# A change to a kernel

A Trainium2 kernel in raw Bass. Each change is traced through the code before it is run; then its result is given, and at the end why.

## The inputs

From the reference program:

~~~python
kernel_name = 'mk_xattn_ffn_d4_seqx_r8_385ab8'
~~~

The reference program's inputs, by name, type and shape:

~~~text
x: float32 [4, 512, 128]
ctx_1024: float32 [4, 32, 128]
mask_BxSxS2_ik1: int32 [4, 512, 32]
mask_BxS2_bk0: bool [4, 32]
L0_xattn_Wq: float32 [128, 128]
L0_xattn_bq: float32 [128]
L0_xattn_Wk: float32 [128, 128]
L0_xattn_bk: float32 [128]
L0_xattn_Wv: float32 [128, 128]
L0_xattn_bv: float32 [128]
L0_xattn_Wo: float32 [128, 128]
L0_xattn_bo: float32 [128]
L0_ffn_w_router: float32 [8, 128]
L0_ffn_w_gate: float32 [256, 128]
L0_ffn_w_down: float32 [8, 128, 256]
L1_xattn_Wq: float32 [128, 128]
L1_xattn_bq: float32 [128]
L1_xattn_Wk: float32 [128, 128]
L1_xattn_bk: float32 [128]
L1_xattn_Wv: float32 [128, 128]
L1_xattn_bv: float32 [128]
L1_ffn_Wg: float32 [128, 8]
L1_ffn_Ws1: float32 [128, 256]
L1_ffn_Ws3: float32 [128, 256]
L1_ffn_Ws2: float32 [256, 128]
L1_ffn_We1: float32 [8, 128, 256]
L1_ffn_We3: float32 [8, 128, 256]
L1_ffn_We2: float32 [8, 256, 128]
L2_xattn_q_w: float32 [128, 128]
L2_xattn_q_b: float32 [128]
L2_xattn_kv_w: float32 [128, 256]
L2_xattn_kv_b: float32 [256]
L2_xattn_proj_w: float32 [128, 128]
L2_xattn_proj_b: float32 [128]
L2_ffn_ln1_g: float32 [128]
L2_ffn_ln1_b: float32 [128]
L2_ffn_w1: float32 [512, 128]
L2_ffn_b1: float32 [512]
L2_ffn_ln2_g: float32 [512]
L2_ffn_ln2_b: float32 [512]
L2_ffn_w2: float32 [128, 512]
L2_ffn_b2: float32 [128]
L3_xattn_w_q: float32 [128, 128]
L3_xattn_b_q: float32 [128]
L3_xattn_w_k: float32 [128, 128]
L3_xattn_b_k: float32 [128]
L3_xattn_w_v: float32 [128, 128]
L3_xattn_b_v: float32 [128]
L3_xattn_w_o: float32 [128, 128]
L3_xattn_b_o: float32 [128]
L3_ffn_Wg: float32 [128, 12]
L3_ffn_Wup: float32 [12, 128, 512]
L3_ffn_bup: float32 [12, 512]
L3_ffn_Wdown: float32 [12, 512, 128]
L3_ffn_bdown: float32 [12, 128]
~~~

## The kernel

This version passes the check below. Parts that the changes do not touch are left out, as marked.

~~~python
import concourse.bass as bass
import numpy as np
from concourse import mybir
from contextlib import ExitStack
F32 = mybir.dt.float32
F16 = mybir.dt.float16
BF16 = mybir.dt.bfloat16
I32 = mybir.dt.int32
U32 = mybir.dt.uint32
U8 = mybir.dt.uint8
ALU = mybir.AluOpType
ACT = mybir.ActivationFunctionType
AX = mybir.AxisListType.X
P = 128
BATCHES, SEQ, KEYS = 4, 512, 32
TILES = SEQ // P
NTILES = BATCHES * TILES
HEADS, DEPTH = 16, 8
QUADS = 4
VCOLS = 36
E0, E1, E3 = 8, 8, 12
# ... lines 22 to 27 stand in the diff
MAGIC = float(0x5F3759DF)
W_GATE = 0
W_DOWN0 = W_GATE + 256
W_1 = W_DOWN0 + 2 * E0 * P
W_3 = W_1 + S1 * 256
W_2 = W_3 + S1 * 256
W_UP = W_2 + S1 * 256
W_DOWN3 = W_UP + E3 * 512
W_COLS = W_DOWN3 + E3 * 512
PIECE = 384
PIECES = W_COLS // PIECE
PIECES_L0 = -(-W_1 // PIECE)
PIECES_L1 = -(-W_UP // PIECE)
Q, K, V, O = 0, 1, 2, 3
ATT_AT = {0: 0, 1: 4, 2: 7, 3: 11}
C_BQ = {0: 0, 1: 2, 2: 4, 3: 6}
C_BK = {0: 1, 1: 3, 2: 5, 3: 7}
C_G1, C_B1, C_G2, C_B2, C_BUP = 8, 9, 10, 14, 18
C_COLS = C_BUP + 4 * E3
R_BV = {0: 0, 1: 128, 2: 256, 3: 384}
R_COLS = 512
B_O = {0: 0, 2: 128, 3: 256}
B_2, B_1 = 384, 512
B_COLS = 1024
K_ID, K_TRI, K_HEAD, K_QUAD, K_IOTA = 0, 128, 256, 272, 276
K_COLS = K_IOTA + 12
STAGES = 8
LN_COUNT = 16
class Chain:
    def __init__(self, eng, sem, per, rnd):
        self.eng, self.sem, self.per, self.rnd, self.at = eng, sem, per, rnd, 0
    def then(self, ins, between=None):
        self.at += 1
        ins.then_inc(self.sem, 1)
        if between:
            between()
        self.eng.wait_ge(self.sem, self.rnd * self.per + self.at)
    def done(self):
        assert self.at == self.per, (self.at, self.per)
def bcast(ap, axis, count):
    shape = list(ap.shape)
    shape.insert(axis, count)
    return ap.unsqueeze(axis).to_broadcast(shape)
def build(nc, x, ctx, attw, cols, rows, biases, router, moe_w, mlp_w, bdown, mask1, mask2, consts, out):
    stack = ExitStack()
    with stack:
        def sb(name, shape, dt=F32):
            return stack.enter_context(nc.sbuf_tensor(name, shape, dt))
        def sem(name):
            return stack.enter_context(nc.semaphore(name))
        def sems(prefix, *names):
            return {n: sem(f"{prefix}_{n}") for n in names}
        X = sb("X", [P, NTILES, P])
        ctxT = sb("ctxT", [P, BATCHES, QUADS, KEYS])
        aw = sb("aw", [P, 15, P])
        col = sb("col", [P, C_COLS])
        row = sb("row", [P, R_COLS])
        bias16 = sb("bias16", [1, 2, B_COLS], F16)
        wr = sb("wr", [P, E0 + E1 + E3])
        raw = [sb(f"raw{i}", [P, PIECE]) for i in range(2)]
        scaled = [sb(f"scaled{i}", [P, PIECE]) for i in range(2)]
        scale64 = sb("scale64", [P, 1])
        WH = sb("WH", [P, W_COLS], F16)
        WL = sb("WL", [P, W_COLS], F16)
        mw = sb("mw", [P, 2, 512])
        bd = sb("bd", [E3, P])
# ... lines 94 to 101 left out
        ones16 = sb("ones16", [P, P], F16)
        ones = sb("ones", [P, P])
        onesb = sb("onesb", [1, P], BF16)
        m2b = sb("m2b", [1, BATCHES, HEADS, KEYS], BF16)
        kT = sb("kT", [P, 4, BATCHES, KEYS])
        kbd02 = sb("kbd02", [P, BATCHES, HEADS, KEYS])
        kbd = {0: kbd02, 2: kbd02, 3: sb("kbd3", [P, BATCHES, HEADS, KEYS])}
        vbd = {l: sb(f"vbd{l}", [P, BATCHES, QUADS, VCOLS]) for l in (0, 2, 3)}
        v1 = sb("v1", [KEYS, BATCHES, P])
        xn = sb("xn", [P, TILES, P])
        xnT = sb("xnT", [P, SEQ])
        xh = sb("xh", [P, BATCHES, SEQ], F16)
        xl = sb("xl", [P, BATCHES, SEQ], F16)
        qT = sb("qT", [P, SEQ])
        big = sb("big", [P, 2, 4, SEQ])
        sub = [big[:, 0, j, :].rearrange("p (h k) -> p h k", k=KEYS) for j in range(2)]
        prob = [big[:, 0, 2 + j, :] for j in range(2)]
        probT = [big[:, 1, j, :].rearrange("p (c t) -> p c t", t=P) for j in range(2)]
        hh = sb("hh", [P, 2, 4, SEQ], F16)
        hl = sb("hl", [P, 2, 4, SEQ], F16)
        mx = sb("mx", [P, 2, HEADS])
        rinv = sb("rinv", [P, QUADS, 4])
        o = sb("o", [P, TILES, P])
        vrep = o
        oT = sb("oT", [P, SEQ])
        cwT = oT[0:E3, :]
        p1T = oT[0:KEYS, :]
        norm_x, norm_h = ({"stats": sb(f"stats_{i}", [P, TILES, 6]), "mean": sb(f"mean_{i}", [P, TILES]),
                           "var": sb(f"var_{i}", [P, TILES]), "rstd": sb(f"rstd_{i}", [P, TILES]),
                           "tmp": sb(f"tmp_{i}", [P, TILES])} for i in "xh")
        gate = sb("gate", [P, TILES, 12])
        logit3 = sb("logit3", [P, TILES, 12])
        gexp = sb("gexp", [P, TILES, 12])
        gtmp = sb("gtmp", [P, TILES, 12])
        pick = sb("pick", [P, TILES, 12])
        top = sb("top", [P, TILES, 8])
        topi = sb("topi", [P, TILES, 8], U32)
        gsum = sb("gsum", [P, TILES])
        gden = sb("gden", [P, TILES])
        gmax = sb("gmax", [P, TILES])
        mask16 = sb("mask16", [P, TILES, E0], F16)
        before = sb("before", [P, TILES + 1, E0], F16)
        cw = sb("cw", [P, TILES, 12])
        acc = o
        bias32 = big[0:1, 1, 2:4, :].rearrange("p a b -> p (a b)")
        inv1 = mx[:, 0, 0:TILES]
        allow, penal, s1a, s1b = (big[:, 1, 2, i * P:(i + 1) * P].rearrange("p (t k) -> p t k", k=KEYS)
                                  for i in range(4))
        qsum = sb("qsum", [P, 2])
        qs = sb("qs", [P, 4, 2])
        wq = mw
        pb = [stack.enter_context(nc.psum_tensor(f"pb{i}", [P, 512], F32)) for i in range(8)]
        hl_f = [hl[:, j, 0:2, :].bitcast(F32).rearrange("p a b -> p (a b)").rearrange("p (c t) -> p c t", t=P)
                for j in range(2)]
        ld = sems("ld", "first", "x0", "rows", "x", "att", "small", "const", "mlp", "m1", "m2", "bd", "stored")
        ld_w = [sem(f"ld_w{i}") for i in range(2)]
        w = sems("w", "raw_used")
        pre = sems("pre", "bias", "kT_mm", "kT", "v_mm", "v", "const", "kbd", "vbd", "dve", "abs", "abs_mm", "quant")
        shared = ("ln", "xn", "xT_mm", "xT", "q_mm", "q", "scores", "subbed", "exped", "pT_mm", "pT", "av",
                  "dve", "x")
        many = ("dve2", "normed", "oT_mm", "oT", "proj")
        heads_sems = sems("heads", *shared, *many)
        A = {0: heads_sems, 1: sems("single", *shared), 2: heads_sems, 3: heads_sems}
        ROUND0 = {0: 0, 1: 0, 2: BATCHES, 3: 2 * BATCHES}
        common = ("ln", "xn", "xT_mm", "xT", "xh", "xl", "route_mm", "diff", "gexp", "dve", "cw", "up", "act", "hh",
                  "split", "down", "acc", "x")
        own = {0: ("masks", "count_mm"), 1: ("prod",), 3: ("cwT_mm", "cwT", "bias_mm", "bias")}
        F = {l: sems(f"f{l}", *common, *own[l]) for l in (0, 1, 3)}
        M = sems("m", "ln", "xn", "ln2", "xn2", "xT_mm", "xT", "up", "gelu", "dve", "n", "nT_mm", "nT", "down", "x")
        block = stack.enter_context(nc.Block())
        XADD = {"a0": (A[0]["x"], 1, 0), "f0": (F[0]["x"], 1, 0), "a1": (A[1]["x"], 1, 0), "f1": (F[1]["x"], 1, 0),
                "a2": (A[2]["x"], 1, ROUND0[2]), "f2": (M["x"], 1, 0), "a3": (A[3]["x"], 1, ROUND0[3]),
                "f3": (F[3]["x"], 1, 0)}
        SET = {"a0": (A[0], 0), "f0": (F[0], 0), "a1": (A[1], 0), "f1": (F[1], 0), "a2": (A[2], ROUND0[2]),
               "f2": (M, 0), "a3": (A[3], ROUND0[3]), "f3": (F[3], 0)}
        NEXT = {"a0": "f0", "f0": "a1", "a1": "f1", "f1": "a2", "a2": "f2", "f2": "a3", "a3": "f3", "f3": None}
        def following(stage, b, more):
            return (stage, b + 1) if more else (NEXT[stage], 0)
        ORDER = ["a0", "f0", "a1", "f1", "a2", "f2", "a3", "f3"]
        def stage_wait(eng, stage, b):
            n = ORDER.index(stage)
            if n == 0:
                eng.wait_ge(ld["x"], 16)
            else:
                s, k, done = XADD[ORDER[n - 1]]
                eng.wait_ge(s, (b + 1) * k + done)
        def last_stage_wait(eng, b):
            s, k, done = XADD[ORDER[STAGES - 1]]
            eng.wait_ge(s, (b + 1) * k + done)
        def place(e):
            return (0, AT_LAST) if e == S1 - 1 else (e % 2, 0)
        @block.sync
        def _(sp):
            xt = x.rearrange("(t p) d -> p t d", p=P)
            sp.dma_start(ctxT[:, :, :, :], ctx).then_inc(ld["first"], 16)
            sp.dma_start(aw[:, 0:4, :], attw[:, 0:4, :]).then_inc(ld["first"], 16)
            sp.dma_start(X[:, 0:TILES, :], xt[:, 0:TILES, :]).then_inc(ld["x0"], 16)
            sp.dma_start(col[:, :], cols).then_inc(ld["first"], 16)
            sp.dma_start(kc[:, :], consts).then_inc(ld["const"], 16)
            sp.dma_start(row[:, :], rows.to_broadcast([P, R_COLS])).then_inc(ld["rows"], 16)
            sp.dma_start(aw[:, 4:15, :], attw[:, 4:15, :]).then_inc(ld["att"], 16)
            sp.dma_start(bias32, biases).then_inc(ld["rows"], 16)
            sp.dma_start(X[:, TILES:NTILES, :], xt[:, TILES:NTILES, :]).then_inc(ld["x"], 16)
            sp.dma_start(wr[:, :], router).then_inc(ld["small"], 16)
            for n in range(PIECES):
                if n >= 2:
                    sp.wait_ge(w["raw_used"], n - 1)
                if n == PIECES_L0:
                    sp.dma_start(mw[:, :, :], mlp_w).then_inc(ld["mlp"], 16)
                    sp.dma_start(m1[:, :, :], mask1.rearrange("(t p) k -> p t k", p=P)).then_inc(ld["m1"], 16)
                    sp.dma_start(m2[:, :, :], mask2).then_inc(ld["m2"], 16)
                    sp.dma_start(bd[:, :], bdown).then_inc(ld["bd"], 16)
                sp.dma_start(raw[n % 2][:, :], moe_w[:, n * PIECE:(n + 1) * PIECE]).then_inc(ld_w[n % 2], 16)
            for b in range(BATCHES):
                last_stage_wait(sp, b)
                sp.dma_start(out[b * SEQ:(b + 1) * SEQ, :].rearrange("(t p) d -> p t d", p=P),
                             X[:, b * TILES:(b + 1) * TILES, :]).then_inc(ld["stored"], 16)
            sp.wait_ge(ld["stored"], 16 * BATCHES)
        @block.gpsimd
        def _(pool):
            nc.gpsimd.memset(ones[:, :], 1.0).then_inc(pre["const"], 1)
            nc.gpsimd.memset(ones16[:, :], 1.0).then_inc(pre["const"], 1)
            nc.gpsimd.memset(onesb[:, :], 1.0).then_inc(pre["const"], 1)
            pool.wait_ge(ld["const"], 16)
            nc.gpsimd.tensor_copy(tri16[:, :], kc[:, K_TRI:K_TRI + P]).then_inc(pre["const"], 1)
            nc.gpsimd.memset(before[:, 0, :], 0.0).then_inc(pre["const"], 1)
            nc.gpsimd.memset(scale64[:, :], WSCALE).then_inc(pre["const"], 1)
            pool.wait_ge(pre["const"], 6)
            def keys_apart(l):
                pool.wait_ge(pre["kT"], l + 1)
                for b in range(BATCHES):
                    ins = nc.gpsimd.tensor_tensor(kbd[l][:, b, :, :], bcast(kT[:, l, b, :], 1, HEADS),
# ... lines 234 to 252 left out
            with pool.Fori(0, BATCHES) as b:
                for e in range(S1):
                    j, at = place(e)
                    pool.wait_ge(s["hh"], 2 * (S1 * b + e) + 2)
                    nc.gpsimd.tensor_tensor(hl[:, j, at:at + 2, :], big[:, j, at:at + 2, :], hh[:, j, at:at + 2, :],
                                            ALU.subtract).then_inc(s["split"], 1)
        @block.scalar
        def _(act):
            A_ = nc.scalar.activation
            act.wait_ge(ld["first"], 48)
            def key_copy(l):
                act.wait_ge(pre["kT_mm"], l + 1)
                A_(kT[:, l, :, :], pb[l % 2][:, 0:P].rearrange("p (b k) -> p b k", k=KEYS), ACT.Identity,
                   bias=col[:, C_BK[l]:C_BK[l] + 1]).then_inc(pre["kT"], 1)
# ... lines 267 to 274 left out
            def query(stage, b):
                if stage is not None and stage[0] == "a":
# ... lines 277 to 279 left out
                    A_(qT[:, :], pb[6][:, :], ACT.Identity, bias=col[:, C_BQ[l]:C_BQ[l] + 1]).then_inc(s["q"], 1)
# ... lines 281 to 334 left out
                    if not left:
                        route_exp(1, 0)
                with act.Fori(0, BATCHES - 2) as b:
                    body(b, 2)
                body(BATCHES - 2, 1)
                body(BATCHES - 1, 0)
            def route_exp(l, b):
                s = F[l]
                if l == 1:
                    act.wait_ge(s["route_mm"], b + 1)
                    A_(gexp[:, :, 0:E1], pb[6][:, 0:TILES * E1].rearrange("p (t e) -> p t e", e=E1), ACT.Exp,
                       scale=-1.0).then_inc(s["gexp"], 1)
                else:
                    n = E0 if l == 0 else E3
                    act.wait_ge(s["diff"], b + 1)
                    A_(gexp[:, :, 0:n], gate[:, :, 0:n], ACT.Exp).then_inc(s["gexp"], 1)
            def moe0():
                s = F[0]
                def hidden(b, first=False):
                    for c in range(2):
                        act.wait_ge(s["up"], 2 * b + c + 1)
                        A_(big[:, 0, c, :], pb[c][:, :], ACT.Silu, scale=1.0 / WSCALE).then_inc(s["act"], 1)
                    act.wait_ge(s["act"], 2 * b + 2)
                    if not first:
                        act.wait_ge(s["down"], TILES * b)
                    A_(hh[:, 0, 0:2, :], big[:, 0, 0:2, :], ACT.Copy).then_inc(s["hh"], 1)
                def body(b, more):
                    turned(*following("f0", b, more))
                    query(*following("f0", b, more))
                    if more:
                        route_exp(0, b + 1)
                        hidden(b + 1)
                hidden(0, first=True)
                with act.Fori(0, BATCHES - 1) as b:
                    body(b, True)
                body(BATCHES - 1, False)
            def moe1():
                s = F[1]
                def hidden(b, e, j, at=0):
                    g = S1 * b + e
                    for c in range(2):
                        act.wait_ge(s["up"], 4 * g + 2 * c + 1)
                        A_(big[:, j, at + c, :], pb[c][:, :], ACT.Silu, scale=1.0 / WSCALE).then_inc(s["act"], 1)
                    for c in range(2):
                        act.wait_ge(s["prod"], 2 * g + c + 1)
                        A_(hh[:, j, at + c, :], big[:, j, at + c, :], ACT.Copy).then_inc(s["hh"], 1)
                def pair(b, p, at=0):
                    hidden(b, 2 * p + 1, 1)
                    hidden(b, 2 * p + 2, 0, at)
                def body(b, more):
                    with act.Fori(0, 2) as p:
                        pair(b, p)
                    turned(*following("f1", b, more))
                    pair(b, 2)
                    query(*following("f1", b, more))
                    if more:
                        route_exp(1, b + 1)
                    pair(b, 3, AT_LAST)
                    if more:
                        hidden(b + 1, 0, 0)
                hidden(0, 0, 0)
                with act.Fori(0, BATCHES - 1) as b:
                    body(b, True)
# ... lines 398 to 410 stand in the diff
                def copy_cwT(b):
                    act.wait_ge(s["cwT_mm"], b + 1)
                    A_(cwT[:, :], pb[7][0:E3, :], ACT.Copy).then_inc(s["cwT"], 1)
                def pair(b, p):
                    hidden(b, 2 * p + 1, 1)
                    hidden(b, 2 * p + 2, 0)
                def body(b, more):
                    with act.Fori(0, 2) as p:
                        pair(b, p)
                    if more:
                        turned("f3", b + 1)
                    with act.Fori(2, 4) as p:
# ... lines 423 to 435 stand in the diff
            def mlp():
                s = M
                def prep(b):
                    act.wait_ge(s["xT_mm"], b + 1)
                    A_(xnT[:, :], pb[6][:, :], ACT.Identity, scale=col[:, C_G1:C_G1 + 1],
                       bias=col[:, C_B1:C_B1 + 1]).then_inc(s["xT"], 1)
                def gelu(b, t, first=False):
                    act.wait_ge(s["up"], TILES * b + t + 1)
                    if not first:
                        act.wait_ge(s["n"], TILES * (b - 1) + t + 1)
                    A_(big[:, 1, t, :], pb[t][:, :], ACT.Gelu).then_inc(s["gelu"], 1)
                def affine(b, t):
                    act.wait_ge(s["nT_mm"], TILES * b + t + 1)
                    if t >= 2:
                        act.wait_ge(s["down"], TILES * b + t - 1)
                    for c in range(4):
                        ins = A_(hl_f[t % 2][:, c, :], pb[4 + t % 2][:, c * P:(c + 1) * P], ACT.Identity,
                                 scale=col[:, C_G2 + c:C_G2 + c + 1], bias=col[:, C_B2 + c:C_B2 + c + 1])
                    ins.then_inc(s["nT"], 1)
                def body(b, left):
                    if left == 0:
                        query("a3", 0)
                    if left:
                        for t in range(TILES):
                            gelu(b + 1, t)
                    for t in range(TILES):
                        affine(b, t)
                    if left > 1:
                        prep(b + 2)
                    elif left:
                        turned("a3", 0)
                prep(0)
                for t in range(TILES):
                    gelu(0, t, first=True)
                prep(1)
                with act.Fori(0, BATCHES - 2) as b:
                    body(b, 2)
                body(BATCHES - 2, 1)
                body(BATCHES - 1, 0)
            for n, stage in enumerate((lambda: heads(0), moe0, single, moe1, lambda: heads(2), mlp,
                                       lambda: heads(3), moe3)):
                if n < STAGES:
                    stage()
        @block.tensor
        def _(pe):
            mm = nc.tensor.matmul
            def pairs(dst, stat, mov, start, stop):
                (sh, sl), (mh, ml) = stat, mov
                mm(dst, sh, mh, start=start, stop=False)
                mm(dst, sl, mh, start=False, stop=False)
                return mm(dst, sh, ml, start=False, stop=stop)
            pe.wait_ge(ld["first"], 48)
            def keys(l):
                if l == 1:
                    pe.wait_ge(ld["att"], 16)
                if l >= 2:
                    pe.wait_ge(pre["kT"], l - 1)
                mm(pb[l % 2][:, 0:P], aw[:, ATT_AT[l] + K, :], ctxT[:, :, 0, :], start=True, stop=True)\
                    .then_inc(pre["kT_mm"], 1)
            def vals(l):
                if l >= 2:
                    pe.wait_ge(pre["v"], l - 1)
                for b in range(BATCHES):
# ... lines 499 to 516 left out
            def first_product(stage, b):
# ... lines 518 to 525 left out
                n, at = ((E0, 0), (E1, E0), None, (E3, E0 + E1))[l]
# ... lines 527 to 533 left out
            def heads(l):
# ... lines 535 to 616 left out
                if l == 0:
                    pe.wait_ge(pre["vbd"], 1)
                    pe.wait_ge(pre["bias"], 2)
# ... lines 620 to 646 left out
            def moe0():
# ... lines 648 to 650 left out
                def count(b):
                    pe.wait_ge(s["masks"], b + 1)
# ... lines 653 to 656 left out
                    ins.then_inc(s["count_mm"], 1)
                def up(b):
                    pe.wait_ge(s["xl"], b + 1)
                    for c in range(2):
                        pairs(pb[c][:, :], gate_w[c], (xh[:, b, :], xl[:, b, :]), True, True).then_inc(s["up"], 1)
                def down(b, t):
# ... lines 663 to 668 left out
                    for n in range(2):
                        for c in range(2):
                            at = W_DOWN0 + c * E0 * P + n * 512
                            tok = slice(t * P, (t + 1) * P)
                            ins = pairs(pb[2 + 2 * (t % 2) + n][:, :], (hh[:, 0, c, tok], hl[:, 0, c, tok]),
                                        (WH[:, at:at + 512], WL[:, at:at + 512]), c == 0, c == 1)
                    ins.then_inc(s["down"], 1)
                def body(b, more):
# ... lines 677 to 680 left out
                    if more:
                        up(b + 1)
# ... lines 683 to 687 left out
                up(0)
# ... lines 689 to 698 left out
            def moe1():
                s = F[1]
                def up(b, e, guard=True):
                    g = S1 * b + e
                    for c in range(2):
                        for i, base in enumerate((W_1, W_3)):
                            if guard and i:
                                pe.wait_ge(s["prod"], 2 * g + c - 1)
                            elif guard:
                                pe.wait_ge(s["act"], 2 * g + c - 1)
                            pairs(pb[2 * i + c][:, :], wpair(base + e * 256 + c * P),
                                  (xh[:, b, :], xl[:, b, :]), True, True).then_inc(s["up"], 1)
                def down(b, e, j, at=0, bank=None):
                    bank = 4 + j if bank is None else bank
                    pe.wait_ge(s["split"], S1 * b + e + 1)
                    for t in range(TILES):
                        tok = slice(t * P, (t + 1) * P)
                        for c in range(2):
                            ins = pairs(pb[bank][:, tok], (hh[:, j, at + c, tok], hl[:, j, at + c, tok]),
                                        wpair(W_2 + e * 256 + c * P), c == 0, c == 1)
                    ins.then_inc(s["down"], 1)
                def pair(b, p):
                    up(b, 2 * p + 1)
                    down(b, 2 * p, 0)
                    up(b, 2 * p + 2)
                    down(b, 2 * p + 1, 1)
                def body(b, more):
                    with pe.Fori(0, 2) as p:
                        pair(b, p)
                    up(b, 5)
                    turn_normal(*following("f1", b, more))
                    down(b, 4, 0)
                    up(b, 6)
                    down(b, 5, 1)
                    if not more:
                        abs_totals()
                    first_product(*following("f1", b, more))
                    pair(b, 3)
                    if more:
                        pe.wait_ge(s["xl"], b + 2)
                        up(b + 1, 0)
                    down(b, S1 - 1, 0, AT_LAST, BANK_LAST)
                pe.wait_ge(w["raw_used"], PIECES_L1)
                pe.wait_ge(s["xl"], 1)
                up(0, 0, guard=False)
                with pe.Fori(0, BATCHES - 1) as b:
                    body(b, True)
                body(BATCHES - 1, False)
            def moe3():
                s = F[3]
                def up(b, e, guard=True):
                    g = E3 * b + e
                    for c in range(4):
                        if guard:
                            pe.wait_ge(s["act"], 4 * g - 3 + c)
                        pairs(pb[c][:, :], wpair(W_UP + e * 512 + c * P),
                              (xh[:, b, :], xl[:, b, :]), True, True).then_inc(s["up"], 1)
                def down(b, e, j):
                    pe.wait_ge(s["split"], E3 * b + e + 1)
                    for t in range(TILES):
                        tok = slice(t * P, (t + 1) * P)
                        for c in range(4):
                            ins = pairs(pb[4 + j][:, tok], (hh[:, j, c, tok], hl[:, j, c, tok]),
                                        wpair(W_DOWN3 + e * 512 + c * P), c == 0, c == 3)
                    ins.then_inc(s["down"], 1)
                def turn_weights(b):
                    pe.wait_ge(s["cw"], b + 1)
                    for t in range(TILES):
                        ins = nc.tensor.transpose(pb[7][0:E3, t * P:(t + 1) * P], gate[:, t, :], ident)
                    ins.then_inc(s["cwT_mm"], 1)
                def bias(b):
                    pe.wait_ge(s["cwT"], b + 1)
                    for t in range(TILES):
                        ins = mm(pb[6][:, t * P:(t + 1) * P], cwT[:, t * P:(t + 1) * P], bd[:, :],
                                 start=True, stop=True)
                    ins.then_inc(s["bias_mm"], 1)
                def pair(b, p):
                    up(b, 2 * p + 1)
                    down(b, 2 * p, 0)
                    up(b, 2 * p + 2)
                    down(b, 2 * p + 1, 1)
                def body(b, more):
                    with pe.Fori(0, 2) as p:
                        pair(b, p)
                    if more:
                        turn_normal("f3", b + 1)
                    pair(b, 2)
                    if more:
                        first_product("f3", b + 1)
                    with pe.Fori(3, 5) as p:
                        pair(b, p)
                    up(b, E3 - 1)
                    if more:
                        turn_weights(b + 1)
                    down(b, E3 - 2, 0)
                    if more:
                        bias(b + 1)
                        up(b + 1, 0)
# ... lines 797 to 806 stand in the diff
                body(BATCHES - 1, False)
            def mlp():
                s = M
                def up(b, t):
                    if t == 0:
                        pe.wait_ge(s["xT"], b + 1)
                    for i in range(2):
                        mm(pb[t][:, :], ones16[0:1, :], bias16[0:1, i, B_1:B_1 + 512], start=i == 0, stop=False)
                    mm(pb[t][:, :], xnT[:, t * P:(t + 1) * P], wq[:, 0, :], start=False, stop=True)\
                        .then_inc(s["up"], 1)
                def turn(b, t):
                    pe.wait_ge(s["n"], TILES * b + t + 1)
                    if t >= 2:
                        pe.wait_ge(s["nT"], TILES * b + t - 1)
                    for c in range(4):
                        ins = nc.tensor.transpose(pb[4 + t % 2][:, c * P:(c + 1) * P],
                                                  big[:, 0, t, c * P:(c + 1) * P], ident)
                    ins.then_inc(s["nT_mm"], 1)
                def down(b, t):
                    dst = pb[7][:, t * P:(t + 1) * P]
                    for i in range(2):
                        mm(dst, ones16[0:1, :], bias16[0:1, i, B_2:B_2 + P], start=i == 0, stop=False)
                    pe.wait_ge(s["nT"], TILES * b + t + 1)
                    for c in range(4):
                        ins = mm(dst, hl_f[t % 2][:, c, :], wq[:, 1, c * P:(c + 1) * P],
                                 start=False, stop=c == 3)
                    ins.then_inc(s["down"], 1)
                def body(b, left):
                    if left == 0:
                        first_product("a3", 0)
                    if left:
                        for t in range(TILES):
                            up(b + 1, t)
                    for t in range(TILES):
                        turn(b, t)
                        if t:
                            down(b, t - 1)
                    down(b, TILES - 1)
                    if left > 1:
                        transposes(6, xn, s["xn2"], s["xT_mm"], b + 2)
                    elif left:
                        turn_normal("a3", 0)
                pe.wait_ge(pre["quant"], 2)
                transposes(6, xn, s["xn2"], s["xT_mm"], 0)
                for t in range(TILES):
                    up(0, t)
                transposes(6, xn, s["xn2"], s["xT_mm"], 1)
                with pe.Fori(0, BATCHES - 2) as b:
                    body(b, 2)
                body(BATCHES - 2, 1)
                body(BATCHES - 1, 0)
            for n, stage in enumerate((lambda: heads(0), moe0, single, moe1, lambda: heads(2), mlp,
                                       lambda: heads(3), moe3)):
                if n < STAGES:
                    stage()
        @block.vector
        def _(dve):
            ts_ = nc.vector.tensor_scalar
            tt = nc.vector.tensor_tensor
            stt = nc.vector.scalar_tensor_tensor
            def context_values(l):
                dve.wait_ge(pre["v_mm"], l + 1)
                src = pb[2 + l % 2]
# ... lines 870 to 885 left out
            def bias_pair():
                nc.vector.tensor_copy(bias16[:, 0, :], bias32).then_inc(pre["bias"], 1)
                dve.wait_ge(pre["bias"], 1)
                tt(bias16[:, 1, :], bias32, bias16[:, 0, :], ALU.subtract).then_inc(pre["bias"], 1)
# ... lines 890 to 1060 left out
            def low_part(l, b):
# ... lines 1062 to 1064 left out
                tt(xl[:, b, :], xnT[:, :], xh[:, b, :], ALU.subtract).then_inc(s["xl"], 1)
# ... lines 1066 to 1097 left out
            def route0(b, k):
# ... lines 1099 to 1114 left out
                elif k < 13:
                    t = k - 9
                    dve.wait_ge(F[0]["dve"], STEPS0 * b + k - 1)
                    tt(before[:, t + 1, :], before[:, t, :], mask16[:, t, :], ALU.add)\
                        .then_inc(F[0]["masks" if k == 12 else "dve"], 1)
                elif k == 13:
                    dve.wait_ge(F[0]["count_mm"], b + 1)
# ... lines 1122 to 1165 left out
            def route3(b, k):
                if k == 0:
                    dve.wait_ge(F[3]["route_mm"], b + 1)
                    nc.vector.tensor_copy(logit3[:, :, :], pb[6][:, 0:TILES * E3]
                                          .rearrange("p (t e) -> p t e", e=E3)).then_inc(F[3]["dve"], 1)
                elif k < 8:
                    if k > 2:
                        dve.wait_ge(F[3]["dve"], STEPS3 * b + k)
                    choose(k - 1, logit3, E3).then_inc(F[3]["dve"], 1)
                elif k == 8:
                    tt(gate[:, :, :], logit3[:, :, :], bcast(top[:, :, 0], 2, E3), ALU.subtract)\
                        .then_inc(F[3]["diff"], 1)
                else:
# ... lines 1179 to 1189 left out
                    else:
                        ins = tt(gate[:, :, :], gtmp[:, :, :], bcast(gden[:, :], 2, E3), ALU.mult)
                    ins.then_inc(F[3]["dve" if k < 13 else "cw"], 1)
            OTHER = {3: "abs", 11: "quant", 16: "quant", 17: "quant", 18: "quant"}
            def small_step(k):
# ... lines 1195 to 1202 left out
                t0, t1 = big[:, 1, 2, :], big[:, 1, 3, :]
                i = int(12 <= k < 17)
                sc, inv = qs[:, 1, i:i + 1], qs[:, 2, i:i + 1]
                if k < 2:
                    ins = stt(big[:, 1, 2 + k, :], mw[:, k, :], -1.0, mw[:, k, :], ALU.mult, ALU.max)
                elif k == 2:
                    ins = nc.vector.reduce_sum(qsum[:, :], big[:, 1, 2:4, :], AX)
# ... lines 1210 to 1233 left out
            def moe0():
                s = F[0]
                def split(b):
                    dve.wait_ge(s["hh"], b + 1)
                    tt(hl[:, 0, 0:2, :], big[:, 0, 0:2, :], hh[:, 0, 0:2, :], ALU.subtract).then_inc(s["split"], 1)
# ... lines 1239 to 1286 left out
                body(BATCHES - 2, 1)
                body(BATCHES - 1, 0)
            def moe1():
                s = F[1]
                def begin(b, first=False):
                    dve.wait_ge(s["cw"], b + 1)
                    nc.vector.tensor_copy(cw[:, :, 0:E1], gate[:, :, 0:E1])
                    if not first:
                        dve.wait_ge(s["x"], b)
                    nc.vector.memset(acc[:, :, :], 0.0).then_inc(s["diff"], 1)
                    dve.wait_ge(s["diff"], b + 1)
                def multiply(b, e):
                    j, at = place(e)
                    for c in range(2):
                        dve.wait_ge(s["act"], 2 * (S1 * b + e) + c + 1)
                        dve.wait_ge(s["up"], 4 * (S1 * b + e) + 2 * c + 2)
                        stt(big[:, j, at + c, :], pb[2 + c][:, :], 1.0 / WSCALE, big[:, j, at + c, :],
                            ALU.mult, ALU.mult).then_inc(s["prod"], 1)
                def body(b, more):
                    def aside(slot):
                        if slot < 17:
                            prep(*following("f1", b, more), slot)
                        elif more and slot == 20:
                            low_part(1, b + 1)
                        elif more and 30 <= slot < 42:
                            route1(b + 1, slot - 30)
                        elif not more and slot < 21:
                            small_step(slot - 17)
                        elif not more and 26 <= slot < 41:
                            small_step(slot - 22)
                        if not more and 28 <= slot < 45:
                            if slot == 43:
                                norm_free("a2", 0)
                            prep("a2", 1, slot - 28)
                    def weights(e):
                        if e < E1:
                            return lambda t: cw[:, t, e:e + 1]
                        return lambda t: 1.0 / (3.0 * WSCALE)
                    for e in range(S1):
                        last = e == S1 - 1
                        if not last:
                            multiply(b, e + 1)
                        elif more:
                            multiply(b + 1, 0)
                        add_expert(s, b, e, S1, BANK_LAST if last else 4 + e % 2, weights(e), aside, 5 * e)
                        aside(5 * e + 4)
                    add_batch(s, b, S1)
                    if more:
                        begin(b + 1)
                begin(0, first=True)
                multiply(0, 0)
                with dve.Fori(0, BATCHES - 1) as b:
                    body(b, True)
                body(BATCHES - 1, False)
            def moe3():
                s = F[3]
                def begin(b, first=False):
                    nc.vector.tensor_copy(cw[:, :, 0:E3], gate[:, :, :])
                    if not first:
                        dve.wait_ge(s["x"], b)
                    dve.wait_ge(s["bias_mm"], b + 1)
                    nc.vector.tensor_copy(acc[:, :, :], pb[6][:, :].rearrange("p (t d) -> p t d", d=P))\
                        .then_inc(s["bias"], 1)
# ... lines 1350 to 1355 stand in the diff
                        ins.then_inc(s["split"], 1)
                def body(b, more):
                    def aside(slot):
                        if not more:
                            return
                        if slot < 17:
                            prep("f3", b + 1, slot)
                        elif slot == 30:
                            low_part(3, b + 1)
                        elif 36 <= slot < 45:
                            route3(b + 1, slot - 36)
                        elif 48 <= slot < 53:
                            route3(b + 1, slot - 39)
                    for e in range(E3):
                        after = (b, e + 1) if e < E3 - 1 else (b + 1, 0)
                        for half in range(2):
                            if e < E3 - 1 or more:
                                split(*after, (e + 1) % 2, half)
                            aside(6 * e + half)
                        add_expert(s, b, e, E3, 4 + e % 2, lambda t: cw[:, t, e:e + 1], aside, 6 * e + 2)
                    add_batch(s, b, E3)
                    if more:
                        begin(b + 1)
                for half in range(2):
                    split(0, 0, 0, half)
                dve.wait_ge(s["cw"], 1)
                begin(0, first=True)
                with dve.Fori(0, BATCHES - 1) as b:
                    body(b, True)
                body(BATCHES - 1, False)
            def prep2(b, step):
                if step < 17:
                    prep("f2", b, step)
                else:
                    if step == 17:
                        dve.wait_ge(M["xn"], b + 1)
                    ln_step(step - 17, LN_COUNT * b, M["ln2"], lambda t: xn[:, t, :], lambda t: xn[:, t, :], M["xn2"])
            def mlp():
                s = M
                def hidden_step(b, k):
                    if k < 2:
                        dve.wait_ge(s["gelu"], TILES * b + 2 * k + 2)
                    ln_step(k, 15 * b, s["dve"], lambda t: big[:, 1, t, :], None, None, 512, norm_h)
                def hidden_norm(b, t):
                    if t == 0:
                        dve.wait_ge(s["dve"], 15 * (b + 1))
                    ts_(big[:, 0, t, :], big[:, 1, t, :], norm_h["mean"][:, t:t + 1], norm_h["rstd"][:, t:t + 1],
                        ALU.subtract, ALU.mult).then_inc(s["n"], 1)
                def add(b):
                    dve.wait_ge(s["down"], TILES * b + TILES)
                    xs = X[:, bass.ds(TILES * b, TILES), :]
                    tt(xs, pb[7][:, :].rearrange("p (t d) -> p t d", d=P), xs, ALU.add).then_inc(s["x"], 1)
                def statistics(b, ahead, steps):
                    for step in range(4, 15):
                        ahead(step)
                    for k in range(15):
                        hidden_step(b, k)
                        for step in (2 * k + 15, 2 * k + 16):
                            if step < steps:
                                ahead(step)
                def body(b, left):
                    def ahead(step):
                        if left > 1:
# ... lines 1419 to 1445 left out
def layout(i):
# ... lines 1447 to 1457 left out
    cols = [i["L0_xattn_bq"][:, None], i["L0_xattn_bk"][:, None], i["L1_xattn_bq"][:, None],
# ... lines 1459 to 1462 left out
            i["L3_ffn_bup"].reshape(4 * E3, P).T]
# ... lines 1464 to 1473 left out
    down3 = i["L3_ffn_Wdown"].reshape(E3, 4, P, P).transpose(2, 0, 1, 3).reshape(P, -1)
# ... lines 1475 to 1509 left out
~~~

## The check

Each version is built for the chip and then run in the instruction-level simulator with its race detector on. The run must end, and the outputs must be finite and agree with the reference within bounds. A version can fail by a data race, a semaphore race, a deadlock, NaN or inf, wrong values, a read of memory that it has not written, or a refusal by the build. The simulator fills memory that was never written with NaN and refuses most reads of bytes that still belong to an earlier tile.

## Change 1, to the kernel above

~~~diff
--- before.py
+++ after.py
@@ -22,6 +22,7 @@
 S1 = E1 + 1
 AT_LAST = 2
 BANK_LAST = 7
+BY_DVE = 9
 CAPACITY = -(-BATCHES * SEQ * 5 // (E0 * 4))
 WSCALE = 64.0
 EPS = 1e-5
@@ -398,13 +399,13 @@
                 body(BATCHES - 1, False)
             def moe3():
                 s = F[3]
-                def hidden(b, e, j):
+                def hidden(b, e, j, high=True):
                     g = E3 * b + e
                     for c in range(4):
                         act.wait_ge(s["up"], 4 * g + c + 1)
                         A_(big[:, j, c, :], pb[c][:, :], ACT.Gelu, scale=1.0 / WSCALE,
                            bias=col[:, bass.ds(C_BUP + 4 * e + c, 1)]).then_inc(s["act"], 1)
-                        if c >= 2:
+                        if high and c >= 2:
                             act.wait_ge(s["act"], 4 * g + 2 * c - 2)
                             A_(hh[:, j, 2 * c - 4:2 * c - 2, :], big[:, j, 2 * c - 4:2 * c - 2, :], ACT.Copy)\
                                 .then_inc(s["hh"], 1)
@@ -423,13 +424,14 @@
                         pair(b, p)
                     if more:
                         route_exp(3, b + 1)
-                    pair(b, 4)
+                    hidden(b, BY_DVE, 1, high=False)
+                    hidden(b, BY_DVE + 1, 0)
                     hidden(b, E3 - 1, 1)
                     if more:
                         copy_cwT(b + 1)
                         hidden(b + 1, 0, 0)
+                copy_cwT(0)
                 hidden(0, 0, 0)
-                copy_cwT(0)
                 with act.Fori(0, BATCHES - 1) as b:
                     body(b, True)
                 body(BATCHES - 1, False)
@@ -797,10 +799,9 @@
                     down(b, E3 - 1, 1)
                 pe.wait_ge(w["raw_used"], PIECES)
                 pe.wait_ge(pre["quant"], 3)
-                pe.wait_ge(s["xl"], 1)
-                up(0, 0, guard=False)
                 pe.wait_ge(A[3]["x"], BATCHES + ROUND0[3])
                 turn_weights(0)
+                up(0, 0, guard=False)
                 bias(0)
                 with pe.Fori(0, BATCHES - 1) as b:
                     body(b, True)
@@ -1350,6 +1351,9 @@
                     dve.wait_ge(s["bias"], b + 1)
                 def split(b, e, j, half):
                     at = slice(2 * half, 2 * half + 2)
+                    if e == BY_DVE and half == 0:
+                        dve.wait_ge(s["act"], 4 * (E3 * b + e) + 4)
+                        nc.vector.tensor_copy(hh[:, j, :, :], big[:, j, :, :]).then_inc(s["hh"], 2)
                     dve.wait_ge(s["hh"], 2 * (E3 * b + e) + half + 1)
                     ins = tt(hl[:, j, at, :], big[:, j, at, :], hh[:, j, at, :], ALU.subtract)
                     if half:
~~~

### Trace

1. The hunks in order.
 - Constant `BY_DVE = 9`.
 - ACT `hidden` of `moe3` gains `high`; with False it skips both `hh` copies and both `s["hh"]` increments.
 - ACT `body`: `pair(b, 4)` is unrolled into experts 9 (`high=False`, j=1) and 10 (j=0).
 - ACT prologue: `copy_cwT(0)` now precedes `hidden(0, 0, 0)`.
 - PE prologue: the `xl` wait goes; `up(0, 0)` moves behind the `A[3]["x"]` wait and `turn_weights(0)`.
 - DVE `split`: for e=9, half 0, it waits on `act`, copies `big[:, 1]` to `hh[:, 1]`, and increments `hh` by 2.

2. Can the prologue deadlock? PE waits `cw` ≥ 1 in `turn_weights(0)`, transposes into pb7, then issues `up(0,0)` and waits `cwT` in `bias(0)`. ACT waits `cwT_mm` ≥ 1, copies, then waits for `up`. DVE's `moe3` starts with `split(0,0,0,half)`, which needs `hh`, thus `up`, thus `cw`. No `route3(0, ...)` call stands in `moe3`, so `cw` for batch 0 comes from the earlier stage on the same DVE stream. No cycle appears.

3. Does dropping `pe.wait_ge(s["xl"], 1)` expose `xl`? `cw` and `xl` are both DVE increments. In the loop `low_part(3, b+1)` is slot 30 and `route3` starts at slot 36; `up(b + 1, 0)` there already has no `xl` wait and comes after `turn_weights(b + 1)`. DVE is strict FIFO by the Trainium skill's tensor engine page. The batch-0 order lies in lines left out, so nothing is held against it. The `A[3]["x"]` wait now also precedes the writes to pb0..3, and `cwT`, an alias of `oT`, is written after `cwT_mm`.

4. Operands of the new copy: `big[:, j, :, :]` F32 to `hh[:, j, :, :]` F16, both SBUF, same partitions, 2048 elements each. All four producers are covered by `act` ≥ 4(12b+9)+4. The old `hh[:, 1]` was read by `down(b, 7, 1)`, which PE issues before `up(b, 9)`; the four gelus need that `up`. This write is ordered.

5. Count of `hh`: two per expert, 24 per batch, still. For b=0: experts 0..8 give 18, DVE's copy gives 19 and 20, expert 10 gives 21 and 22, expert 11 gives 23 and 24. The totals agree with the waits `2 * (E3 * b + e) + half + 1`, provided the increments come in this order. Two engines now add to one semaphore.

6. Is ACT's expert 10 held until DVE's copy of expert 9 has finished? Its first increment needs `up` ≥ 4·10+3=43 and `act` ≥ 4·10+2=42, the latter its own. PE's `up(0, 10)` comes after `up(0, 9)` and `down(0, 8, 0)`; its guards are `act` ≥ 37..40, the gelus of expert 9. `down(0, 8, 0)` needs `split` ≥ 9, which is DVE's split of expert 8. No link leads to DVE's copy of expert 9. `down(0, 9, 1)`, which does need `split` ≥ 10, comes after `up(0, 10)`.

7. Where is DVE meanwhile? After split 8 (loop e=7) it runs `add_expert` for 7 and asides, then `split(0, 9, 1, 0)`. ACT can run all gelus of 9, then of 10, and issue both copies into `hh[:, 0]`, taking `hh` from 18 to 20.

8. What does that break? After its copy, DVE executes `dve.wait_ge(s["hh"], 2 * (E3 * b + e) + half + 1)`, i.e. 19, then 20 for half 1. It is meant to be met by the copy's own +2, but ACT's expert-10 increments meet it as well. The subtract then reads `hh[:, 1]` with the copy possibly unfinished. The Vector page of the Trainium skill says the drain does not make a same-engine read-after-write safe, so FIFO issue does not close this. In the former code ACT made every `hh` increment, in order. The last batch has the same picture at 24·3+18.

9. Does the rest hold? Expert 11 reuses j=1 after `down(b, 9, 1)`, behind `split` of 9. Expert 10 writes `hh[:, 0]` and `big[:, 0]` after `down(b, 8, 0)`. These close. The increment of 2 on a compute instruction is unusual: the skill's overview speaks of steps of 1, a small chance of a build refusal.

10. The ranking: wait 19 on `hh` can be met by increments of two engines that nothing orders, in every batch; the stale `hh` read is its consequence and depends on timing. A semaphore race is the forecast.

Verdict before the run: it fails with a semaphore race (chance of passing: 8 in 100).

### Result

The version failed with a semaphore race.

~~~text
SemaphoreRace: DVE (I-9543) waits for semaphore $212 f3_hh >= 19, which can be met by DVE (I-9537) (incremented it to 20) and also by Activation (I-1460) (incremented it to 21): on hardware the wait may pass after either.
~~~

## Trying a fix

Steps 6 to 8 found it: DVE's wait for `f3_hh` >= 19 counts its copy's step to 20, while Activation's expert 10 can also step the semaphore. A repair can order expert 10's first `hh` increment after DVE's; a wait on Activation does, leaving its gelus free until then.

~~~diff
--- before.py
+++ after.py
@@ -400,5 +400,5 @@
             def moe3():
                 s = F[3]
-                def hidden(b, e, j, high=True):
+                def hidden(b, e, j, high=True, behind_dve=False):
                     g = E3 * b + e
                     for c in range(4):
@@ -406,4 +406,6 @@
                         A_(big[:, j, c, :], pb[c][:, :], ACT.Gelu, scale=1.0 / WSCALE,
                            bias=col[:, bass.ds(C_BUP + 4 * e + c, 1)]).then_inc(s["act"], 1)
+                        if behind_dve and c == 2:
+                            act.wait_ge(s["hh"], 2 * g)
                         if high and c >= 2:
                             act.wait_ge(s["act"], 4 * g + 2 * c - 2)
@@ -426,5 +428,5 @@
                         route_exp(3, b + 1)
                     hidden(b, BY_DVE, 1, high=False)
-                    hidden(b, BY_DVE + 1, 0)
+                    hidden(b, BY_DVE + 1, 0, behind_dve=True)
                     hidden(b, E3 - 1, 1)
                     if more:
~~~

The new wait asks for 24b+20, which Activation's own 24b+18 cannot reach without DVE's +2. Later increments then follow the counted ones, so the waits for 19 and 20 are sound. DVE's copy needs only expert 9's gelus and earlier work, so no cycle appears. The remaining risk is the moved prologue, whose `xl` and routing order partly rests on left-out lines; it seems modest. Chance of passing: 88 in 100.

The patched version passed the check.

The run confirms that the wait for 2·g before expert 10's `hh` copies satisfies the check; it was not run on a chip. The patch cures the fault. It gives up an overlap: expert 10's fourth gelu and both copies now follow DVE's copy. "Activation's own 24b+18" is wrong after batch 0: its own increments are 22b+18, and DVE's earlier copies give the other 2b. The moved prologue was not run alone.

## Why change 1 failed

The message shows a wait that two engines' increments can meet. An increment that a wait for at least a count did not count is safe when it is ordered after the wait, or after the increments that the wait counted; it races when it is ordered after neither and the wait can also be met by it, as with Activation's increment for expert 10. Before the change ACT alone incremented `hh`, in expert order, so each count named one set of copies.

A chip is exposed too (not run): with the wait met early, the subtract may read `hh` while the copy is in flight.

The trace in hindsight. The forecast was right, and steps 6 to 8 decided it. Recounted, 43, 42, 37..40, split 9 and split 10 all hold. Step 3 left the batch-0 order of `xl` and `cw` to left-out lines; the patched version also leaves the `xl` wait out, so the check accepts its removal there. Step 9's doubt about an increment of 2 is settled for the build and the check: the failing version reached the simulator, and the patched version keeps that increment and passes.

To carry over. When part of one engine's work moves to a second engine but keeps the first engine's counting semaphore, check whether the first engine's next increment can arrive before the moved one and satisfy its wait; a separate count for the new producer cures that, and so does ordering the first engine's next increment behind the moved one or behind the wait that counts it.
